# A change to a kernel

A Trainium2 kernel in Tile. Each change is traced through the code before it is run; then its result is given, and at the end why.

## The inputs

From the reference program:

~~~python
kernel_name = 'mk_perceiver_d1_seqx_r2_e246e9'
~~~

The reference program's inputs, by name, type and shape:

~~~text
x: float32 [8, 64, 512]
ctx_1024: float32 [8, 1601, 512]
L0_xattn_Wq: float32 [512, 512]
L0_xattn_bq: float32 [512]
L0_xattn_Wk: float32 [512, 512]
L0_xattn_bk: float32 [512]
L0_xattn_Wv: float32 [512, 512]
L0_xattn_bv: float32 [512]
L0_xattn_Wo: float32 [512, 512]
L0_xattn_bo: float32 [512]
L0_attn_Wk: float32 [512, 64]
L0_attn_Wv: float32 [512, 64]
L0_attn_Wq: float32 [8, 512, 64]
L0_attn_Wp: float32 [512, 512]
L0_attn_bp: float32 [512]
L0_ffn_rW: float32 [512, 8]
L0_ffn_rb: float32 [8]
L0_ffn_W1: float32 [8, 512, 2048]
L0_ffn_b1: float32 [8, 2048]
L0_ffn_W2: float32 [8, 2048, 512]
L0_ffn_b2: float32 [8, 512]
L0_ffn_sW1: float32 [2, 512, 2048]
L0_ffn_sb1: float32 [2, 2048]
L0_ffn_sW2: float32 [2, 2048, 512]
L0_ffn_sb2: float32 [2, 512]
~~~

## The kernel

This version passes the check below. Parts that the changes do not touch are left out, as marked.

~~~python
from contextlib import ExitStack, nullcontext
import numpy as np
import concourse.bass as bass
import concourse.tile as tile
from concourse import mybir
from concourse.masks import make_identity
from concourse._compat import with_exitstack
F32 = mybir.dt.float32
U32 = mybir.dt.uint32
I32 = mybir.dt.int32
AF = mybir.ActivationFunctionType
ALU = mybir.AluOpType
AX = mybir.AxisListType
PSUM = bass.MemoryType.PSUM
P = 128
B, SQ, E = 8, 64, 512
SKV = 1601
NT = B * SQ
NTT = NT // P
NC = E // P
H1, HD1 = 16, 32
NG = H1 // 4
# ... lines 23 to 27 left out
NHC = HID // P
NQ = 4
QW = HID // NQ
QC = NHC // NQ
EPS = 1e-5
NEG = -1e30
SEC = 512
NSEC = SKV // SEC
TAIL = SKV - NSEC * SEC
HF = SEC // 2
# ... lines 38 to 42 left out
class Plan:
    def __init__(self):
        self.units, self.others, self.now = [], [], 0.0
    def add(self, length, fn):
        self.units.append((self.now, fn))
        self.now += length
    def at(self, time, fn):
        self.others.append((time, len(self.others), fn))
    def emit(self):
        todo = sorted(self.others, key=lambda o: o[:2])
        for time, fn in self.units:
            while todo and todo[0][0] <= time:
                todo.pop(0)[2]()
# ... lines 56 to 58 left out
class InOrder:
    def __init__(self, tc, engine):
        self.tc, self.engine, self.last = tc, engine, None
    def bind(self):
        self.last = False
    def __getattr__(self, name):
        def ask(*args, **kw):
            with self.tc.issue_after(self.last.ins) if self.last else nullcontext():
                ins = getattr(self.engine, name)(*args, **kw)
            if self.last is not None:
                self.last = ins
            return ins
        return ask
@with_exitstack
def perceiver_kernel(
    ctx: ExitStack,
    tc: tile.TileContext,
    x, ctxT, wqT, wkT, wvT, woT, bq, bk, bv, bo,
# ... lines 77 to 79 left out
):
    nc = tc.nc
    act = InOrder(tc, nc.scalar)
    def pool(name, bufs, **kw):
        return ctx.enter_context(tc.tile_pool(name=name, bufs=bufs, **kw))
    const = pool("const", 1)
    big = pool("big", 1)
    w8p = pool("w8", 14)
    atp = pool("at", 5)
    npp = pool("np", 7)
    snp = pool("sn", 2)
    tlp = pool("tl", 2)
# ... lines 92 to 100 left out
    dram = pool("slots", 1, space=bass.MemoryType.DRAM)
    def w8(name):
        return w8p.tile([P, NC, 512], F32, tag="w8", name=name)
    def at4(name):
        return atp.tile([P, 1024], F32, tag="at", name=name)
    def np2(name):
        return npp.tile([P, 512], F32, tag="np", name=name)
    def sd(name):
        return sdp.tile([P, 512], F32, tag="sd", name=name)
    def psa(name):
        return ps_a.tile([P, 512], F32, tag="a", name=name)
    psx = psa
    def tiles(n):
        return [(t, min(P, n - t * P)) for t in range((n + P - 1) // P)]
    secs = [(b, k) for b in range(B) for k in range(NSEC)]
    def load_w(src, name, eng=None, chunks=1):
        t = w8(name)
        k = NC // chunks
        for c in range(0, NC, k):
            (eng or nc.sync).dma_start(
                out=t[:, c : c + k, :],
                in_=src[c * P : (c + k) * P, :].rearrange("(c p) f -> p c f", p=P),
            )
        return t
    cxs = {}
    def load_cx(i, chunks=1):
        b, k = secs[i]
        cxs[i] = w8("cx")
        n = NC // chunks
        for c in range(0, NC, n):
            nc.sync.dma_start(
                out=cxs[i][:, c : c + n, :],
                in_=ctxT[b, c * P : (c + n) * P, k * SEC : (k + 1) * SEC].rearrange(
# ... lines 134 to 139 stand in the diff
        for f in range(0, 512, n):
            nc.sync.dma_start(
                out=cxs[0][:, c, f : f + n], in_=ctxT[0, c * P : (c + 1) * P, f : f + n]
            )
            nc.scalar.dma_start(
                out=wk[:, c, f : f + n], in_=wkT[c * P : (c + 1) * P, f : f + n]
            )
    def bias_cols(src, n, name):
        t = const.tile([P, n], F32, name=name)
        nc.gpsimd.dma_start(out=t, in_=src)
        return t
    def bias_row(src, n, name):
        t = const.tile([P, n], F32, name=name)
# ... lines 153 to 158 stand in the diff
        nc.sync.dma_start(out=res[:, tt, :], in_=x[tt * P : (tt + 1) * P, :])
    wq = load_w(wqT, "wq", nc.scalar)
    bq_t = bias_cols(bq, NC, "bq_t")
    bo_t = sd("bo_t")
    def load_small(src, name):
        t = const.tile([P, NC, src.shape[1]], F32, name=name)
        nc.gpsimd.dma_start(out=t, in_=src.rearrange("(c p) f -> p c f", p=P))
        return t
    ident = const.tile([P, P], F32, name="ident")
    make_identity(nc, ident)
    eps_t = const.tile([P, 1], F32, name="eps_t")
    nc.vector.memset(eps_t, EPS)
    one_t = const.tile([P, 1], F32, name="one_t")
    nc.vector.memset(one_t, 1.0)
    ones = const.tile([P, P], F32, name="ones")
    nc.vector.memset(ones, 1.0)
    ps = psa("ps_one")
    for _ in range(9):
        nc.tensor.matmul(ps[:, :P], ones, ones, start=True, stop=True)
    qT = big.tile([P, NG, NT], F32, name="qT")
    mask = const.tile([P, 1, SQ], F32, name="mask")
    nc.gpsimd.memset(mask, 0.0)
    for j in range(2):
        m = mask[j * SQ : (j + 1) * SQ, 0, :]
        nc.gpsimd.affine_select(
            out=m, in_=m, compare_op=ALU.is_ge, fill=NEG, base=0,
# ... lines 185 to 201 left out
    xs = dram.tile([ROWS, E], F32, name="xs")
    ys_d = dram.tile([TOT + 1, E], F32, name="ys_d")
    yo_d = dram.tile([P + 1, E], F32, name="yo_d")
    xn_d = dram.tile([NTT, P, E], F32, name="xn_d")
    def clear():
        zero = np2("zero")
        nc.gpsimd.memset(zero, 0.0)
        clear.done = nc.gpsimd.dma_start(
            out=xs.rearrange("(n p) e -> p n e", p=P),
            in_=zero.rearrange("p (o e) -> p o e", o=1).to_broadcast([P, ROWS // P, E]),
# ... lines 212 to 214 left out
    class Norm:
# ... lines 216 to 222 left out
        def factors(self):
            self.rs = lnp.tile([P, 1], F32, name="ln_rs")
            act.activation(self.rs, self.mv[:, 1:2], AF.Sqrt, bias=eps_t)
            nc.vector.reciprocal(self.rs, self.rs)
            self.nb = lnp.tile([P, 1], F32, name="ln_nb")
            nc.vector.scalar_tensor_tensor(
                self.nb, self.mv[:, 0:1], -1.0, self.rs, ALU.mult, ALU.mult
            )
        def apply(self, xn):
            act.activation(
                xn, res[:, self.tt, :], AF.Identity, bias=self.nb, scale=self.rs
            )
    def transposed(dst, xn):
        pt = psx("pt").rearrange("p (c t) -> p c t", c=NC)
        for c in range(NC):
            nc.tensor.transpose(pt[:, c, :], xn[:, c * P : (c + 1) * P], ident)
        act.copy(dst, pt)
    def cols(t):
        return t.rearrange("p (c t) -> p c t", c=NC)
    plan = Plan()
    FULL = 3.43
    PROD = FULL / 2
    kTs, vs, attn = {}, {}, {}
    wkp, wvp = {}, {}
    def weight_parts(w, name):
        parts = {"a11": w[:, 0:2, 0:256], "a12": w[:, 2:4, 0:256],
                 "a21": w[:, 0:2, 256:512], "a22": w[:, 2:4, 256:512]}
        t = w8(name).rearrange("p k (c f) -> p k c f", c=2)
        for k in range(4):
            parts[f"s{k + 1}"] = t[:, k]
        for d, a, b, op in (("s1", "a21", "a22", ALU.add), ("s2", "s1", "a11", ALU.subtract),
# ... lines 254 to 264 stand in the diff
            t = w8("tx").rearrange("p k (c s) -> p k c s", c=2)
            tparts[i] = right_parts(cx) | {f"t{n + 1}": t[:, n] for n in range(4)}
        d, a, b = RIGHT[k]
        p = tparts[i]
        context_part.last = nc.gpsimd.tensor_tensor(p[d], p[a], p[b], ALU.subtract)
    ORDER = (("A", "a11", "b11"), ("C", "a12", "b21"), ("A", "s2", "t2"), ("B", "s1", "t1"),
             ("A", "s3", "t3"), ("B", "s4", "b22"), ("A", "a22", "t4"))
    def multiply(ps, w, x, keys, first=True, last=True):
        for k in range(ps.shape[1]):
            for c in range(2):
                l, r = (w, x) if keys else (x, w)
                nc.tensor.matmul(
                    ps[:, k, :], l[:, c, k * P : (k + 1) * P], r[:, c, :],
# ... lines 278 to 284 stand in the diff
            if not keys or half is None:
                if scale is None:
                    act.copy(dst, src)
                else:
                    act.activation(dst, src, AF.Copy, scale=scale)
                return
            for k in range(2):
                g = 2 * half + k
                act.activation(
                    dst[:, k], src[:, k], AF.Identity, bias=bias[:, g : g + 1],
                    scale=1.0 if scale is None else scale,
                )
        def join(dst, ps):
            if scale is None:
                nc.vector.tensor_tensor(dst, ps, dst, ALU.add)
            else:
                products.join = nc.vector.scalar_tensor_tensor(
                    dst, ps, scale, dst, ALU.mult, ALU.add
                )
# ... lines 304 to 321 stand in the diff
                join(st[0, 0], ps)
            elif n == 2:
                copy(st[0, 1], ps, 0)
# ... lines 325 to 331 stand in the diff
                join(st[0, 1], ps)
            else:
                copy(st[1, 0], ps, 1)
        return [lambda n=n: unit(n) for n in range(len(ORDER))]
    def first_keys():
        kTs[0] = w8("kT")
        ps = [psa("ps_k0") for _ in range(NG)]
        for c in range(NC):
            n = 256 if c == 0 else 512
            for f in range(0, 512, n):
                for g in range(NG):
                    nc.tensor.matmul(
                        ps[g][:, f : f + n], wk[:, c, g * P : (g + 1) * P],
                        cxs[0][:, c, f : f + n],
                        start=c == 0 and f == 0, stop=c == NC - 1, skip_group_check=True,
                    )
        for g in range(NG):
            act.activation(kTs[0][:, g, :], ps[g], AF.Identity, bias=bk_t[:, g : g + 1])
    def plain_values(cx, dst, w):
        ps = psa("ps_v0")
        for c in range(NC):
# ... lines 353 to 408 stand in the diff
            return tails[b, "k"], tails.get((b, "v")), TAIL
        i, k = b * NSEC + t // (SEC // P), t % (SEC // P)
        v = vs[i][:, k, :] if i in vs else None
        return kTs[i][:, :, k * P : (k + 1) * P], v, P
    def first_rows(tt):
        if tt == 0:
            first_rows.x = w8("xnT0")
        xn = sd("xn0")
        norm = Norm(tt)
        norm.stats()
        norm.factors()
        norm.apply(xn)
        transposed(first_rows.x[:, :, tt * P : (tt + 1) * P], xn)
        cxs["q"] = first_rows.x
    def add_bo(tt):
        with tc.issue_after(context_part.last.ins):
            nc.gpsimd.tensor_add(res[:, tt, :], res[:, tt, :], bo_t)
    wqp = {}
    Q_SCALE = float(1.0 / np.sqrt(HD1))
    def weigh_bq():
        nc.vector.tensor_scalar_mul(bqs_t, bq_t, Q_SCALE)
    bqs_t = const.tile([P, NC], F32, name="bqs_t")
    totals = {}
    parts = {}
    UNITS = [range(t, min(t + 2, per)) for t in range(0, per, 2)]
    def width(u):
        return len(UNITS[u]) * NG * SQ
    def score(b, u):
        n = len(UNITS[u])
        ps = parts[b, u] = [
            psa("ps_s")[:, : width(u)].rearrange("p (k g q) -> p k g q", k=n, g=NG)
            for _ in range(4)
        ]
        for k, t in enumerate(UNITS[u]):
            kT, _, w = tile_of(b, t)
            halves = [slice(0, w)] if w % 64 else [slice(o, o + 64) for o in range(0, w, 64)]
            for g in range(NG):
                for j in range(4):
                    rows = slice(32 * j, 32 * j + 32)
                    for h in halves:
                        nc.tensor.matmul(
                            ps[j][h, k, g, :], kT[rows, g, h], qT[rows, g, b * SQ : (b + 1) * SQ],
                            start=True, stop=True, skip_group_check=True,
                        )
    def convert(b, u, j):
        w, n, k = tile_of(b, UNITS[u][0])[2], width(u), len(UNITS[u])
        r = j // 2
        if j % 2 == 0:
            attn[b, u, r] = at4("at")
        at = attn[b, u, r]
        pos = at[:w, (j % 2) * n : (j % 2 + 1) * n]
        ps = parts[b, u][j][:w].rearrange("p k g q -> p (k g q)")
        neg = np2("neg")[:w, :n]
        act.activation(neg, ps, AF.Relu, scale=-1.0)
        act.activation(pos, ps, AF.Relu)
        act.activation(neg, neg, AF.Identity, bias=one_t[:w])
# ... lines 465 to 468 left out
        if u == 0 and r == 0:
            totals[b] = totp.tile([P, 2, 2, NG * SQ], F32, name="tot")
        tot = totals[b][:w, r]
        at = at[:w, : 2 * n].rearrange("p (j k c) -> p j k c", j=2, k=k)
        if u == 0:
            nc.gpsimd.tensor_add(tot, at[:, :, 0], at[:, :, 1])
        else:
            for i in range(k):
                nc.gpsimd.tensor_add(tot, tot, at[:, :, i])
    accs = {}
    def weigh(b, u):
        n = len(UNITS[u])
        if u == 0:
            accs[b] = ps_o.tile([P, NG, SQ], F32, tag="o", name="ps_o")
        at = [
            attn.pop((b, u, r))[:, : 2 * width(u)].rearrange(
                "p (j k g q) -> p j k g q", j=2, k=n, g=NG
# ... lines 486 to 488 left out
        for k, t in enumerate(UNITS[u]):
            _, v, w = tile_of(b, t)
            for g in range(NG):
                for j in range(4):
                    nc.tensor.matmul(
                        accs[b][32 * j : 32 * j + 32, g, :],
                        v[:w, (4 * g + j) * 32 : (4 * g + j + 1) * 32],
                        at[j // 2][:w, j % 2, k, g, :],
                        start=t == 0 and g == 0, stop=t == per - 1, skip_group_check=True,
                    )
        if u == len(UNITS) - 1:
            acc = accs.pop(b)
            accs[b] = accp.tile([P, NG, SQ], F32, name="o_sb")
            act.copy(accs[b], acc)
    ctT = {}
    recs = {}
    def sums(b):
        ps = psx("ps_sum")[:, : 4 * SQ]
        a = totals.pop(b)
        for j in range(4):
            nc.tensor.matmul(
                ps[32 * j : 32 * j + 32], ones[:, 0:32], a[:, j // 2, j % 2, :],
                start=True, stop=True, skip_group_check=True,
            )
        recs[b] = accp.tile([P, NG, SQ], F32, name="rec")
        act.copy(recs[b], ps.rearrange("p (g q) -> p g q", g=NG))
        sums.last = nc.vector.reciprocal(recs[b], recs[b])
    def finish(b):
        rec = recs.pop(b)
        if b % 2 == 0:
            ctT[b // 2] = sd("ctT")
        dst = cols(ctT[b // 2])[:, :, (b % 2) * SQ : (b % 2 + 1) * SQ]
        nc.gpsimd.tensor_mul(rec, accs.pop(b), rec)
        nc.gpsimd.tensor_tensor(
            dst, rec, bv_t.rearrange("p (g o) -> p g o", o=1).to_broadcast([P, NG, SQ]), ALU.add,
# ... lines 524 to 528 left out
    def chain(tt):
        st = {}
        halves = [slice(bb * SQ, (bb + 1) * SQ) for bb in range(2)]
        def project():
            ps = psx("ps_wo")
            c, wo = cols(ctT.pop(tt)), st.pop("wo")
            for g in range(NG):
                nc.tensor.matmul(ps, c[:, g, :], wo[:, g, :], start=g == 0, stop=g == NG - 1)
# ... lines 537 to 541 left out
        def apply():
# ... lines 543 to 553 left out
            st["wq"] = load_w(aWq, "awq")
        def turn():
            st["x"] = cols(sd("xnT_a"))
            transposed(st["x"], st.pop("xn"))
        def keys():
            ps = psx("ps_akv")[:, :P]
            wkv = st.pop("wkv")
            for k in range(2):
                cols_k = slice(k * HD2, (k + 1) * HD2)
                for c in range(NC):
                    for half in halves:
                        l, r = wkv[:, c, cols_k], st["x"][:, c, half]
                        if k:
                            l, r = r, l
                        nc.tensor.matmul(
                            ps[half, cols_k], l, r, start=c == 0, stop=c == NC - 1,
                            skip_group_check=True,
                        )
            st["kv"] = qhp.tile([P, P], F32, name="akv")
            act.copy(st["kv"], ps)
        def queries():
            ps = psx("ps_aq").rearrange("p (h q) -> p h q", h=H2)
            wq = st.pop("wq")
            for h in range(H2):
                for c in range(NC):
                    for half in halves:
                        nc.tensor.matmul(
                            ps[half, h, :], wq[:, c, h * HD2 : (h + 1) * HD2],
                            st["x"][:, c, half], start=c == 0, stop=c == NC - 1,
                            skip_group_check=True,
                        )
            st["qh"] = qhp.tile([P, H2, SQ], F32, name="aqh")
            act.mul(st["qh"], ps, float(E ** -0.5))
            st["wp"] = load_w(aWp, "awp")
        def scores():
            shape = [P, 2 * NP2, SQ]
            ps = [
                psx("ps_as")[:, : NP2 * SQ].rearrange("p (n s) -> p n s", s=SQ) for _ in halves
            ]
            for p in range(NP2):
                for bb, half in enumerate(halves):
                    nc.tensor.matmul(
# ... lines 596 to 598 left out
                        start=True, stop=True, skip_group_check=True,
# ... lines 600 to 608 left out
            nc.vector.tensor_tensor(s, s, mx.to_broadcast(shape), ALU.subtract)
# ... lines 610 to 617 left out
        def flip():
            pt = cols(psx("pt_s"))
            for p in range(NP2):
                for bb, half in enumerate(halves):
                    nc.tensor.matmul(
                        pt[half, p, :], st["s"][:, bb * NP2 + p, :], ident,
                        start=True, stop=True, skip_group_check=True,
                    )
            st["aT"] = sd("aT")
            act.copy(st["aT"], pt.rearrange("p a r -> p (a r)"))
        def values():
            po = psx("po_a")
            aT = st.pop("aT")
            for half in halves:
                nc.tensor.matmul(
                    po[half], st["kv"][half, HD2:], aT[half],
                    start=True, stop=True, skip_group_check=True,
                )
            po = po.rearrange("p (a j q) -> p a j q", a=NP2, j=2)
            st["oT"] = cols(sd("oT"))
            for half in halves:
                for j in range(2):
                    act.copy(
                        st["oT"][j * HD2 : (j + 1) * HD2, :, half], po[half, :, j, :]
                    )
        def output():
            ps = psx("ps_ap")
            o, wp = st.pop("oT"), st.pop("wp")
# ... lines 646 to 655 left out
        def rows():
            if tt == 0:
                shared_x["x"] = w8("xnT")
            transposed(shared_x["x"][:, :, tt * P : (tt + 1) * P], xns[tt])
            if tt < NTT - 1:
                xns.pop(tt)
# ... lines 662 to 672 left out
        return [start], [
            (project, 2), (factors, 2), (apply, 2), (turn, 0.5), (keys, 1), (queries, 1),
            (scores, 1), (exps, 2), (flip, 2), (values, 1),
            (output, 1), (factors, 2), (apply2, 2), (rows, 0.5), (gate, 1),
        ]
    def load_quarter(which, a, bb, e, q):
        if which == 0:
            w1t = w8("w1t")
# ... lines 681 to 687 left out
        w2t = w8("w2t")
        load_quarter.last = nc.sync.dma_start(
# ... lines 690 to 693 left out
    def room(n, name):
        if n == NC * 512:
            return w8(name).rearrange("p k f -> p (k f)")
        return at4(name) if n == 1024 else np2(name)[:, :n]
    class Halves:
# ... lines 699 to 701 left out
        def start(self):
            self.x = right_parts(self.source(), self.n)
            t = room(4 * self.n, "xt").rearrange("p (k c s) -> p k c s", k=4, c=2)
            self.x |= {f"t{n + 1}": t[:, n] for n in range(4)}
            for d, a, b in RIGHT:
                nc.vector.tensor_tensor(self.x[d], self.x[a], self.x[b], ALU.subtract)
        def load(self, k, q):
            self.w[k, q] = weight_parts(self.weights(k, q), f"sw{k}")
        def hidden(self, q):
            st = {}
            hf = self.n // 2
            def gelu(f, r, src=None):
                for k in range(2):
                    nc.scalar.activation(
                        st[f, r][:, k], (st[f, r] if src is None else src)[:, k], AF.Gelu,
                        bias=self.bias(q * QC + 2 * f + k),
                    )
            def join(f, r, ps):
                self.joined = nc.vector.tensor_tensor(st[f, r], ps, st[f, r], ALU.add)
                gelu(f, r)
            def unit(n):
                bank, a, b = ORDER[n]
                if n == 0:
                    h = self.h[q] = room(4 * self.n, "hq").rearrange("p (k s) -> p k s", k=4)
                    for f in range(2):
                        for r in range(2):
                            st[f, r] = h[:, 2 * f : 2 * f + 2, r * hf : (r + 1) * hf]
                fresh = bank not in st
                if fresh:
                    st[bank] = psa("ps_hh")[:, : 2 * hf].rearrange("p (k n) -> p k n", k=2)
                ps = st[bank]
                multiply(ps, self.w[0, q][a], self.x[b], True, first=fresh)
                if n in (0, 2, 3):
                    nc.scalar.copy(st[{0: (0, 0), 2: (0, 1), 3: (1, 1)}[n]], ps)
                elif n == 6:
                    gelu(1, 0, ps)
                else:
                    join(*{1: (0, 0), 4: (1, 1), 5: (0, 1)}[n], ps)
            return [lambda n=n: unit(n) for n in range(len(ORDER))]
        def combine(self, qs):
# ... lines 742 to 744 left out
            for k, q in enumerate(qs):
                p = self.right[q] = right_parts(self.h[q], self.n)
                t = pair()
                p |= {"t1": t[:, 0], "t2": t[:, 1], "t3": p["b12"], "t4": t4[:, k]}
            with tc.issue_after(self.joined.ins):
                for part in (RIGHT[:2], RIGHT[2:]):
                    for q in qs:
                        p = self.right[q]
                        for d, a, b in part:
                            nc.vector.tensor_tensor(p[d], p[a], p[b], ALU.subtract)
        def rows(self, i):
# ... lines 756 to 758 left out
            def unit(n):
                bank, a, b = ORDER[n]
                fresh = bank not in st
                if fresh:
                    st[bank] = psa("ps_hr")[:, : tt * 256].rearrange("p (k n) -> p k n", k=tt)
                ps = st[bank]
                if n == 0:
                    self.combine(qs)
                for q in qs:
                    multiply(
                        ps, self.w[1, q][a], self.right[q][b], False,
                        first=fresh and q == qs[0], last=q == qs[-1],
# ... lines 771 to 774 left out
        def units(self):
            todo = []
            for i, qs in enumerate(self.passes):
                first = [self.hidden(q) for q in qs]
                if self.n == SEC:
# ... lines 780 to 782 left out
                def begin(i=i, qs=qs, fn=first[0]):
                    with tc.issue_after(self.joined.ins) if i else nullcontext():
# ... lines 785 to 789 left out
                todo += [begin] + first[1:] + self.rows(i)
            return todo
    class SharedHalves(Halves):
        def __init__(self, e, qs, t0=0, n=SEC, store=False):
# ... lines 794 to 799 left out
        def bias(self, hc):
            return b1_t[:, self.e, hc : hc + 1]
        def put(self, i, n, f, r, ps):
            tt = self.n // 2 // P
            fs = slice(f * 256, (f + 1) * 256)
            y = res[:, self.t0 + r * tt : self.t0 + (r + 1) * tt, fs]
            for k in ((0, 1) if self.store and n == len(ORDER) - 1 else (slice(0, tt),)):
# ... lines 807 to 811 left out
            if n < NTT:
                with tc.issue_after(added.ins):
                    for j in range(2):
                        join_answer(back.pop((n, j)), n, j)
            for f, r, at_n in ((0, 0, 3), (1, 1, 4), (0, 1, 5), (1, 0, 6)):
                if n == at_n:
                    for k, queue in enumerate((nc.sync, nc.scalar)):
                        tt = 2 * r + k
                        fs = slice(f * 256, (f + 1) * 256)
# ... lines 821 to 824 left out
    def banks(n):
        return [psa("y") for k in range(n)]
    def first_load(k, q):
        w0[k, q] = load_quarter(k, sW1, sW2, 0, q)
    def first_hidden(hc):
        q, r = hc // QC, hc % QC
        if r == 0:
            h0[q] = w8("hTq")
        ps = psa("ps_h0")
        for c in range(NC):
            nc.tensor.matmul(
                ps[:, :N0], w0[0, q][:, c, r * P : (r + 1) * P], shared_x["x"][:, c, :N0],
                start=c == 0, stop=c == NC - 1,
            )
        act.activation(h0[q][:, r, :N0], ps[:, :N0], AF.Gelu, bias=b1_t[:, 0, hc : hc + 1])
    def first_second(hc):
        q, r = hc // QC, hc % QC
        if hc == 0:
            y0.extend(banks(NTT - 1))
        for tt in range(NTT - 1):
            y = y0[tt]
            nc.tensor.matmul(
                y, h0[q][:, r, tt * P : (tt + 1) * P], w0[1, q][:, r, :],
                start=hc == 0, stop=hc == N1 - 1,
            )
            if hc == N1 - 1:
                nc.vector.scalar_tensor_tensor(
                    res[:, tt, :], y, 1.0 / NSH, res[:, tt, :], ALU.mult, ALU.add
                )
    SPT = SEC // P
    tiles_in = [(b, t) for b in range(B) for t in range(per)]
    there = {}
    for i, (b, k) in enumerate(secs):
# ... lines 858 to 877 stand in the diff
                plan.add(PROD, u)
            for u in products("q", True, wqp, qT, Q_SCALE, bqs_t):
                plan.add(PROD, u)
            asked = plan.now
            for n in range(4):
                plan.at(asked - 9.0 + 1.5 * n, lambda n=n: context_part(0, n))
            for u in values0[2:]:
                plan.add(PROD, u)
            for tt in range(NTT):
                plan.at(plan.now + 4.0 * tt, lambda tt=tt: add_bo(tt))
            plan.add(0.0, act.bind)
        else:
            for u in products(i, True):
                plan.add(PROD, u)
            there[i] = plan.now
            for u in products(i, False):
                plan.add(PROD, u)
        last = len(plan.units)
        if i + 1 < len(secs):
            start = plan.now - 14 * PROD
            if i == 0:
                plan.at(0.1, lambda: load_cx(1))
                for n in range(4):
                    plan.at(plan.now - 8.0 + 2.0 * n, lambda n=n: context_part(1, n))
            else:
                plan.at(start + 0.1, lambda i=i: load_cx(i + 1))
# ... lines 904 to 913 stand in the diff
    nu = len(UNITS)
    place = [b * per + UNITS[u][0] for b, u in units]
    lag = max(
        there[b * NSEC + UNITS[u][-1] // SPT] - n * step
        for (b, u), n in zip(units, place) if u < nu - 1
    ) + 1.5
    lag = max(lag, 8 * FULL - 2 * step)
    when = [max(lag + n * step, asked + 1.0 + 0.8 * n * step) for n in place]
    wide = [len(UNITS[u]) for _, u in units]
    weighed = [t + (n + 1.5) * step for t, n in zip(when, wide)]
    weighed[-1] = when[-1] + 11.0
    def begin(u):
        score(*units[u])
        convert(*units[u], 0)
    for u, time in enumerate(when):
        plan.at(weighed[u], lambda u=u: weigh(*units[u]))
        plan.at(time, lambda u=u: begin(u))
        for j in range(1, 4):
# ... lines 932 to 937 stand in the diff
            b = 2 * tt + bb
            last = (b + 1) * nu - 1
            done = weighed[last]
            plan.at(min(when[last] + 2.4 * step, done), lambda b=b: sums(b))
            plan.at(done + 1.0, lambda b=b: finish(b))
        pre, steps = chain(tt)
        for fn in pre:
            plan.at(done - 10.0, fn)
        time = done + 1.0
        for fn, wide in steps:
            time += gap * (wide if tt < NTT - 1 else min(wide, 1))
            if fn in asks and tt < NTT - 1:
                time = min(t for t in when if t >= time - 8.0) + 6.0
            plan.at(time, fn)
    plan.at(end - 40.0, lambda: first_load(0, 0))
    plan.at(end - 20.0, lambda: first_load(0, 1))
    order = [("h", hc) for hc in range(QC)]
    for hc in range(QC, N1):
        order += [("h", hc), ("y", hc - QC)]
    order += [("y", hc) for hc in range(N1 - QC, N1)]
    loads = [(1, 0), (1, 1)]
    for k, (kind, hc) in enumerate(order):
        if k % 4 == 0 and k // 4 < len(loads):
            plan.add(0.0, lambda a=loads[k // 4]: first_load(*a))
        if kind == "h":
            plan.add(FULL * N0 / 512, lambda hc=hc: first_hidden(hc))
        else:
            plan.add(FULL * N0 / 512, lambda hc=hc: first_second(hc))
    REST = range(NQ // 2, NQ)
    for e in range(NSH):
        blk = SharedHalves(e, REST, 0, 2 * P)
        if e == 0:
            def fetch(blk=blk):
                with tc.issue_after(sums.last.ins):
# ... lines 972 to 974 left out
            plan.at(weighed[-1] + 1.5, fetch)
        plan.add(0.0, blk.start)
        for k, u in enumerate(blk.units()):
            plan.add(PROD / 2 if k < 2 * len(ORDER) else PROD, u)
# ... lines 979 to 1004 left out
    def probabilities(top):
        nc.vector.tensor_tensor(
            pr, top[:, :, 0:2], top[:, :, 0:1].to_broadcast([P, NTT, 2]), ALU.subtract
# ... lines 1008 to 1022 left out
    def route():
# ... lines 1024 to 1027 left out
        before = gp.tile([P, NTT + 1, NEXP], F32, name="before")
# ... lines 1029 to 1035 left out
        nc.vector.scalar_tensor_tensor(key, count, float(NEXP), iota, ALU.mult, ALU.subtract)
# ... lines 1037 to 1054 left out
        nc.vector.tensor_tensor(over, cnt_k, cap_t, ALU.subtract)
# ... lines 1056 to 1064 left out
        nc.vector.scalar_tensor_tensor(
            far_k, upto[:, 0:NEXP], float(P), cap_t, ALU.mult, ALU.subtract
# ... lines 1067 to 1100 left out
        for tt in range(NTT):
            for j in range(2):
# ... lines 1103 to 1107 left out
                for other in puts:
                    tc.declare_no_dep(put.ins, other.ins, reason="rows of different slots")
                whole(put, [clear.done], "the zeroes come first")
                puts.append(put)
    def weigh_biases():
# ... lines 1113 to 1116 left out
        for tt in range(NTT):
            nc.tensor.transpose(pw[:NE, tt, :], wt[:, tt, :], ident)
# ... lines 1119 to 1123 left out
    def whole(ins, others, reason):
        sync = mybir.DependencyInfo(mybir.DependencyClass.Sync, mybir.DependencyReason.DATA)
        for other in others:
            tc.add_manual_dep(ins.ins, other.ins.name, sync, reason=reason)
    def add_bias(tt):
        wT, b2_t = second_biases
        ps = psx("ps_b2")
# ... lines 1131 to 1135 left out
    class Shared:
# ... lines 1137 to 1147 left out
        def bias(self, hc):
            return b1_t[:, self.e, hc : hc + 1]
        def second(self, hc, hT):
            first, last = hc == self.hcs[0], hc == self.hcs[-1]
# ... lines 1152 to 1154 left out
            for k, tt in enumerate(self.tts):
                y = self.y[k]
                nc.tensor.matmul(
                    y, hT[:, k * P : (k + 1) * P], w2t[:, hc % QC, :], start=first, stop=last
                )
                if last:
# ... lines 1161 to 1165 left out
    class Routed:
        def __init__(self, e, r0, n, dst, o0):
            self.e, self.r0, self.n, self.dst, self.o0 = e, r0, n, dst, o0
# ... lines 1169 to 1173 left out
        def known(self):
            if self.b1e is None:
                if callable(self.e):
# ... lines 1177 to 1187 left out
        def start(self):
            self.x = at4("xgT").rearrange("p (c n) -> p c n", c=NC)
            for s, w in self.parts:
                xg = sd("xg")
                got = nc.gpsimd.dma_start(out=xg[:w], in_=self.source(s, w))
                if isinstance(self.r0, int):
                    whole(got, puts, "rows of all slots")
                pt = cols(psx("pt_x"))
                for c in range(NC):
                    nc.tensor.transpose(pt[:, c, :w], xg[:w, c * P : (c + 1) * P], ident[:w, :w])
                nc.vector.tensor_copy(self.x[:, :, s : s + w], pt[:, :, :w])
            self.x = self.x[:, :, : self.n]
        def bias(self, hc):
            return self.b1e[:, 0, hc : hc + 1]
        def answer(self, s, w, src):
            yo = sd("yo")
            nc.vector.tensor_copy(yo[:w], src)
            nc.gpsimd.dma_start(out=self.dst[self.o0 + s : self.o0 + s + w, :], in_=yo[:w])
        def second(self, hc, hT):
            first, last = hc == 0, hc == NHC - 1
# ... lines 1208 to 1210 left out
            if self.whole:
                for k, (s, w) in enumerate(self.parts):
                    nc.tensor.matmul(
                        self.y[k], hT[:, s : s + w], w2t, start=first, stop=last
                    )
                    if last:
# ... lines 1217 to 1219 left out
            for d in range(NC):
                nc.tensor.matmul(
                    y[d // 2][:, d % 2, :], w2t[:, d * P : (d + 1) * P], hT[:, : self.n],
                    start=first and d % 2 == 0, stop=last, skip_group_check=True,
                )
            if last:
                self.yT = at4("yT")[:, : NC * self.n].rearrange("p (c n) -> p c n", c=NC)
# ... lines 1227 to 1229 left out
        def turn(self):
            for s, w in self.parts:
                pt = ps_o.tile([P, NC, P], F32, tag="o", name="pt_y")
                for d in range(NC):
                    nc.tensor.transpose(pt[:w, d, :], self.yT[:, d, s : s + w], ident)
                self.answer(s, w, pt[:w].rearrange("p c d -> p (c d)"))
    class RoutedHalves(Halves):
# ... lines 1237 to 1242 left out
        def weights(self, k, q):
            with tc.issue_after(load_quarter.last.ins):
                self.of.known()
            return load_quarter(k, W1, W2, self.of.e, q)
        def bias(self, hc):
            return self.of.bias(hc)
        def put(self, i, n, f, r, ps):
            if i == 0 and n == 0:
                self.y = [sd("yo") for _ in range(2)]
# ... lines 1252 to 1256 left out
            if i == len(self.passes) - 1 and n >= 5:
                o = self.of.o0 + r * P
                nc.gpsimd.dma_start(out=self.of.dst[o : o + P, :], in_=self.y[r])
    later = []
    def run(blocks, at=None):
        pending = None
        for n, blk in enumerate(blocks):
            if isinstance(blk, Halves):
                if n == 0:
                    blk.start()
                units = blk.units()
                for k, fn in enumerate(units):
# ... lines 1269 to 1272 left out
                    if at and (n, k) in at:
                        at[n, k]()
                    if k == 3:
                        while later:
                            later.pop(0)()
                    if k == len(units) - 3 and n + 1 < len(blocks):
                        blocks[n + 1].start()
                continue
            for k, hc in enumerate(blk.hcs):
# ... lines 1282 to 1285 left out
                ph = psa("ps_h")
# ... lines 1287 to 1291 left out
                hT = np2("hT")
                nc.scalar.activation(hT[:, : blk.n], ph[:, : blk.n], AF.Gelu, bias=blk.bias(hc))
# ... lines 1294 to 1296 left out
                if at and (n, k) in at:
                    at[n, k]()
                if k == 3:
                    while later:
                        later.pop(0)()
# ... lines 1302 to 1305 left out
        while later:
            later.pop(0)()
# ... lines 1308 to 1312 left out
    def gather(src, idx, tt, j):
        g = sd("g") if j else np2("g")
# ... lines 1315 to 1324 left out
    def gather_all():
# ... lines 1326 to 1328 left out
        with tc.issue_after(asked.ins):
# ... lines 1330 to 1341 left out
    run(
# ... lines 1343 to 1351 left out
        at={
            (0, 0): routing,
            (3, 6): lambda: probabilities(tops.pop()),
# ... lines 1355 to 1373 left out
        nc.vector.tensor_single_scalar(ix, left, float(P), op=ALU.is_lt)
# ... lines 1375 to 1383 left out
def kernel(**inputs):
# ... lines 1385 to 1390 left out
    arrays = {
        "x": a["x"].reshape(NT, E),
        "ctxT": a["ctx_1024"].transpose(0, 2, 1),
# ... lines 1394 to 1403 left out
        "aWq": a["L0_attn_Wq"].transpose(1, 0, 2).reshape(E, H2 * HD2),
# ... lines 1405 to 1427 left out
    args.append(nc.dram_tensor("out_dram", (NT, E), F32, kind="ExternalOutput").ap())
# ... lines 1429 to 1431 left out
    return r.results[0]["out_dram"].reshape(B, SQ, E)
~~~

## The check

Each version is built for the chip and then run in the instruction-level simulator with its race detector on. The run must end, and the outputs must be finite and agree with the reference within bounds. A version can fail by a data race, a semaphore race, a deadlock, NaN or inf, wrong values, a read of memory that it has not written, or a refusal by the build. The simulator fills memory that was never written with NaN and refuses most reads of bytes that still belong to an earlier tile. Tile gives a tile its slot at its first write; tiles of one tag take their slots in the order in which the code first writes them, while other ready work may be reordered; a deadlock over slots is found when the kernel is built.

## Change 1, to the kernel above

~~~diff
--- before.py
+++ after.py
@@ -134,6 +134,22 @@
                     "(c p) s -> p c s", p=P
                 ),
             )
+    def right_parts(x, n=SEC):
+        return {"b11": x[:, 0:2, 0 : n // 2], "b12": x[:, 0:2, n // 2 : n],
+                "b21": x[:, 2:4, 0 : n // 2], "b22": x[:, 2:4, n // 2 : n]}
+    ROUND = TAIL - 1
+    NQB = B // 2
+    def load_tails(h):
+        t = w8("cxt")
+        cxs["t", h] = t[:, :, 0:256]
+        for k in range(NQB):
+            nc.sync.dma_start(
+                out=t[:, :, k * ROUND : (k + 1) * ROUND],
+                in_=ctxT[h * NQB + k, :, NSEC * SEC : SKV - 1].rearrange("(c p) s -> p c s", p=P),
+            )
+        tparts["t", h] = right_parts(t, 256) | {
+            f"t{n + 1}": t[:, n, 256:512].rearrange("p (c s) -> p c s", c=2) for n in range(4)
+        }
     cxs[0], wk = w8("cx"), w8("wk")
     for c in range(NC):
         n = 256 if c == 0 else 512
@@ -153,6 +169,8 @@
         nc.gpsimd.dma_start(out=t, in_=src.partition_broadcast(P))
         return t
     bk_t = bias_cols(bk, NC, "bk_t")
+    tparts = {}
+    load_tails(0)
     wv = load_w(wvT, "wv", nc.scalar)
     res = big.tile([P, NTT, E], F32, name="res")
     for tt in range(NTT):
@@ -254,11 +272,7 @@
                             ("s3", "a11", "a21", ALU.subtract), ("s4", "a12", "s2", ALU.subtract)):
             nc.vector.tensor_tensor(parts[d], parts[a], parts[b], op)
         return parts
-    def right_parts(x, n=SEC):
-        return {"b11": x[:, 0:2, 0 : n // 2], "b12": x[:, 0:2, n // 2 : n],
-                "b21": x[:, 2:4, 0 : n // 2], "b22": x[:, 2:4, n // 2 : n]}
     RIGHT = (("t1", "b12", "b11"), ("t2", "b22", "t1"), ("t3", "b22", "b12"), ("t4", "b21", "t2"))
-    tparts = {}
     def context_part(i, k):
         if k == 0:
             cx = cxs[i]
@@ -278,7 +292,7 @@
                     start=first and k == 0 and c == 0, stop=last and c == 1,
                     skip_group_check=True,
                 )
-    def products(i, keys, w=None, dst=None, scale=None, bias=bk_t):
+    def products(i, keys, w=None, dst=None, scale=None, bias=bk_t, hf=HF, fit=lambda ps: ps):
         st = {}
         w = (wkp if keys else wvp) if w is None else w
         def copy(dst, src, half):
@@ -304,18 +318,26 @@
         def unit(n):
             bank, a, b = ORDER[n]
             if n == 0:
-                t = dst
+                t = dst() if callable(dst) else dst
                 if t is None:
                     t = (kTs if keys else vs)[i] = w8("kT" if keys else "v")
+                kt = hf // P
                 for f in range(2):
                     for r in range(2):
-                        st[f, r] = t[:, 2 * f : 2 * f + 2, r * HF : (r + 1) * HF] if keys else \
-                            t[:, 2 * r : 2 * r + 2, f * 256 : (f + 1) * 256]
+                        if not keys:
+                            st[f, r] = t[:, kt * r : kt * r + kt, f * 256 : (f + 1) * 256]
+                        elif hf == HF:
+                            st[f, r] = t[:, 2 * f : 2 * f + 2, r * HF : (r + 1) * HF]
+                        else:
+                            st[f, r] = t[:, 2 * f : 2 * f + 2, 2 * r : 2 * r + 2, 0:ROUND]
             fresh = bank not in st
             if fresh:
-                st[bank] = psa("ps_k" if keys else "ps_v").rearrange("p (k n) -> p k n", k=2)
+                st[bank] = psa("ps_k" if keys else "ps_v")[:, : 2 * hf].rearrange(
+                    "p (k n) -> p k n", n=hf if keys else 256
+                )
             ps = st[bank]
             multiply(ps, w[a], tparts[i][b], keys, first=fresh)
+            ps = fit(ps)
             if n == 0:
                 copy(st[0, 0], ps, 0)
             elif n == 1:
@@ -325,7 +347,10 @@
             elif n == 3:
                 copy(st[1, 1], ps, None)
             elif n == 4:
-                u3 = snp.tile([P, 2, 256], F32, tag="sn", name="u3")
+                u3 = snp.tile([P, 512], F32, tag="sn", name="u3")[:, : 2 * hf].rearrange(
+                    "p (k n) -> p k n", n=hf if keys else 256
+                )
+                u3 = fit(u3)
                 copy(u3, ps, 1)
                 nc.gpsimd.tensor_add(st[1, 1], st[1, 1], u3)
             elif n == 5:
@@ -353,56 +378,78 @@
             nc.tensor.matmul(ps[:w], cx[:, c, :], wv[:, c, :], start=c == 0, stop=c == NC - 1)
         act.copy(dst, ps[:w])
     tails = {}
-    ROUND = TAIL - 1
-    odd_x = const.tile([P, NC, B], F32, name="odd_x")
+    odd_x = const.tile([P, NC, 32], F32, name="odd_x")
+    nc.vector.memset(odd_x, 0.0)
     for c in range(NC):
         nc.gpsimd.dma_start(
-            out=odd_x[:, c, :],
+            out=odd_x[:, c, 0:B],
             in_=ctxT[:, c * P : (c + 1) * P, SKV - 1 : SKV].rearrange("b p s -> p (b s)"),
         )
-    odd_v = const.tile([B, E], F32, name="odd_v")
+    odd_k = const.tile([P, NG, B], F32, name="odd_k")
+    vt_d = dram.tile([B, TAIL, E], F32, name="vt_d")
     nc.gpsimd.dma_start(out=bo_t, in_=bo.partition_broadcast(P))
     bv_t = bias_cols(bv, NC, "bv_t")
     rb_t = bias_row(rb, NEXP, "rb_t")
     rw_t = load_small(rW, "rw_t")
     b1_t = const.tile([P, NSH, NHC], F32, name="b1_t")
     nc.gpsimd.dma_start(out=b1_t, in_=sb1)
-    def load_tail(b):
-        cx = tails[b, "x"] = tlp.tile([P, NC, 2 * TAIL], F32, name="cxt", bufs=1)
-        for k in range(2):
-            nc.sync.dma_start(
-                out=cx[:, :, k * ROUND : (k + 1) * ROUND],
-                in_=ctxT[b + k, :, NSEC * SEC : SKV - 1].rearrange("(c p) s -> p c s", p=P),
-            )
-        nc.gpsimd.tensor_copy(cx[:, :, 2 * ROUND :], odd_x[:, :, b : b + 2])
-    def tail_keys(b):
-        kT = tlp.tile([P, NG, 2, TAIL], F32, name="kTt")
-        cx = tails[b, "x"]
+    def odd_rows():
+        ps = psa("ps_odd")
+        for c in range(NC):
+            for j in range(4):
+                w = (wk, wv)[j // 2]
+                nc.tensor.matmul(
+                    ps[32 * j : 32 * j + 32, 0:256], odd_x[:, c, :],
+                    w[:, c, (j % 2) * 256 : (j % 2 + 1) * 256],
+                    start=c == 0, stop=c == NC - 1, skip_group_check=True,
+                )
+        rows = [np2("odd") for _ in range(2)]
+        for j in range(4):
+            act.copy(
+                rows[j // 2][0:B, (j % 2) * 256 : (j % 2 + 1) * 256], ps[32 * j : 32 * j + B, 0:256]
+            )
+        nc.scalar.dma_start(
+            out=vt_d[:, ROUND:TAIL, :].rearrange("b o e -> b (o e)"), in_=rows[1][0:B, :]
+        )
+        pt = psa("pt_odd")[:, : NG * B].rearrange("p (g b) -> p g b", g=NG)
         for g in range(NG):
-            ps = psa("ps_kt")[:, : 2 * TAIL]
-            for c in range(NC):
-                nc.tensor.matmul(
-                    ps, wk[:, c, g * P : (g + 1) * P], cx[:, c, :], start=c == 0, stop=c == NC - 1
-                )
-            for s in (slice(0, ROUND), slice(ROUND, TAIL)):
-                act.activation(
-                    kT[:, g, :, s],
-                    ps[:, 2 * s.start : 2 * s.stop].rearrange("p (k s) -> p k s", k=2),
-                    AF.Identity, bias=bk_t[:, g : g + 1],
-                )
-        for k in range(2):
-            tails[b + k, "k"] = kT[:, :, k, :]
-    def tail_values(b):
-        x = tails[b, "x"]
-        ps = psa("ps_vt")
-        for c in range(NC):
-            nc.tensor.matmul(
-                ps, x[:, c, 0 : 2 * ROUND], wv[:, c, :], start=c == 0, stop=c == NC - 1
-            )
-        for k in range(2):
-            v = tails[b + k, "v"] = tlp.tile([P, E], F32, name="vt")
-            act.copy(v[:ROUND], ps[k * ROUND : (k + 1) * ROUND])
-            nc.gpsimd.dma_start(out=v[ROUND:TAIL, :], in_=odd_v[b + k : b + k + 1, :])
+            nc.tensor.transpose(pt[:, g, :], rows[0][0:B, g * P : (g + 1) * P], ident[0:B, 0:B])
+        for g in range(NG):
+            act.activation(odd_k[:, g, :], pt[:, g, :], AF.Identity, bias=bk_t[:, g : g + 1])
+    def tail_parts(h):
+        p = tparts["t", h]
+        for d, a, b in RIGHT:
+            nc.gpsimd.tensor_tensor(p[d], p[a], p[b], ALU.subtract)
+    def tail_products(h):
+        def keys():
+            kT = tlp.tile([P, NG, NQB, TAIL], F32, name="kTt", bufs=1)
+            nc.gpsimd.tensor_copy(
+                kT[:, :, :, ROUND:TAIL].rearrange("p g b o -> p g (b o)"),
+                odd_k[:, :, h * NQB : (h + 1) * NQB],
+            )
+            for k in range(NQB):
+                tails[h * NQB + k, "k"] = kT[:, :, k, :]
+            return kT
+        def values():
+            v = tails["v", h] = at4("vh").rearrange("p (k e) -> p k e", k=2)
+            return v
+        ku = products(
+            ("t", h), True, dst=keys, hf=P,
+            fit=lambda ps: ps.rearrange("p k (b s) -> p k b s", s=ROUND),
+        )
+        vu = products(("t", h), False, dst=values, hf=P)
+        def last():
+            vu[-1]()
+            v = tails.pop(("v", h))
+            for k in range(NQB):
+                nc.sync.dma_start(
+                    out=vt_d[h * NQB + k, 0:ROUND, :],
+                    in_=v[(k % 2) * ROUND : (k % 2 + 1) * ROUND, k // 2, :],
+                )
+        return ku[:2] + vu[:2] + ku[2:] + vu[2:-1] + [last]
+    def load_vt(b):
+        tails[b, "v"] = tlp.tile([P, E], F32, name="vt")
+        nc.sync.dma_start(out=tails[b, "v"][0:TAIL, :], in_=vt_d[b])
     per = NSEC * SEC // P + 1
     def tile_of(b, t):
         if t == per - 1:
@@ -858,20 +905,20 @@
         if i == 0:
             plan.add(4 * FULL, first_keys)
             there[i] = plan.now
-            plan.at(0.05, lambda: (load_tail(0), weigh_bq(), wqp.update(weight_parts(wq, "sq"))))
-            plan.add(FULL, lambda: plain_values(odd_x, odd_v, B))
-            plan.add(FULL, lambda: tail_keys(0))
-            plan.add(FULL, lambda: tail_values(0))
+            def early():
+                tail_parts(0)
+                wkp.update(weight_parts(wk, "sk"))
+                wvp.update(weight_parts(wv, "sv"))
+                weigh_bq()
+                wqp.update(weight_parts(wq, "sq"))
+            plan.at(0.05, early)
+            plan.add(2.0, odd_rows)
+            for u in tail_products(0):
+                plan.add(PROD / 2, u)
             for tt in range(NTT):
                 plan.add(0.5, lambda tt=tt: first_rows(tt))
             for n in range(4):
                 plan.at(plan.now + 0.01 * n, lambda n=n: context_part("q", n))
-            def sums_of_weights(to, w, name):
-                with tc.issue_after(products.join.ins):
-                    to.update(weight_parts(w, name))
-            plan.at(plan.now + 3.5 * PROD, lambda: sums_of_weights(wvp, wv, "sv"))
-            plan.at(plan.now + 7.5 * PROD, lambda: sums_of_weights(wkp, wk, "sk"))
-            wvp.update({"a11": wv[:, 0:2, 0:256], "a12": wv[:, 2:4, 0:256]})
             tparts[0] = right_parts(cxs[0])
             values0 = products(0, False)
             for u in values0[:2]:
@@ -904,10 +951,11 @@
                 for n in range(4):
                     plan.at(plan.now - (6.5 - 1.5 * n) * PROD, lambda i=i, n=n: context_part(i + 1, n))
         if k == NSEC - 1:
-            if b % 2 == 0 and b:
-                plan.at(plan.now - 20.0, lambda b=b: load_tail(b))
-                plan.add(FULL, lambda b=b: tail_keys(b))
-                plan.add(FULL, lambda b=b: tail_values(b))
+            if b == NQB:
+                plan.at(plan.now - 30.0, lambda: load_tails(1))
+                plan.at(plan.now - 15.0, lambda: tail_parts(1))
+                for u in tail_products(1):
+                    plan.add(PROD / 2, u)
     end = plan.now
     step = (end - 14.0) / len(tiles_in)
     units = [(b, u) for b in range(B) for u in range(len(UNITS))]
@@ -932,6 +980,8 @@
             plan.at(time + 0.25 * j * wide[u] * step, lambda u=u, j=j: convert(*units[u], j))
         if u == 3 * nu:
             plan.at(time, clear)
+        if units[u][1] == nu - 1:
+            plan.at(time, lambda b=units[u][0]: load_vt(b))
     for tt in range(NTT):
         gap = 5.0 if tt < NTT - 1 else 3.2
         for bb in range(2):
~~~

### Trace

1. The hunks in order.
 - h1: `right_parts` moves up; `ROUND`=64 and `NQB`=4 are set; `load_tails(h)` takes a `w8` tile `cxt` (tag `w8`, 14 slots).
 - h2: `tparts` is created early and `load_tails(0)` is called.
 - h3 and h4: the old definitions go; `products` gains `hf` and `fit`.
 - h5: `dst` may be callable; `st`, the banks and `u3` get shapes from `hf`.
 - h6: `odd_x` widens to 32 columns; `odd_k`, DRAM `vt_d`, `odd_rows`, `tail_parts`, `tail_products` and `load_vt` replace the per-pair tail code.
 - h7 to h9: the plan is rewired. All weight sums come at 0.05, the second tail group falls at b=4, and `load_vt` runs at each last unit.

2. Constants. SKV=1601 and NSEC=3, so TAIL=65 and ROUND=64. Four batches of 64 columns fill 0:256 of `cxt`. `right_parts(t, 256)` gives `b11` as chunks 0:2, columns 0:128, and `b12` as columns 128:256. Each t-part is `t[:, n, 256:512]` seen as [P,2,128]. The data half is written by four DMAs and the other half by `tail_parts`. Within `RIGHT`, `t1` precedes `t2`, and `t2` precedes `t4`. No part is read before its write.

3. Keys through `products` with hf=128. The bank is `[:, :256]` with n=128, so k=2. `multiply` uses stationary `w[:, c, k*P:...]` of 128 columns and a moving operand of 128 columns.
 - Does k=1, c=0 without `start` pick up old data? The first matmul clears the bits of the whole bank, as the Trainium skill's PSUM page states, so k=1 overwrites. Closed.
 - `fit` makes [P,2,2,64] after the matmuls, and `st[f,r]` is `t[:, 2f:2f+2, 2r:2r+2, 0:64]`, the same shape. r=0 holds columns 0:128, which are batches 0 and 1, matching `2*r:2*r+2`.
 - `u3` goes through the same `fit`, and its GpSimd add has SBUF operands only.

4. Values with hf=128. n=256 gives k=1, so `ps.shape[1]`=1. The stationary is `x[:, c, 0:128]` and the moving operand `w[:, c, :]` has 256 columns. kt=1, so `st[f,r]` is `t[:, r:r+1, f*256:...]` of [P,1,256] in `vh` [P,2,512]. Row r*128+s belongs to batch 2r+s//64. The store reads `v[(k%2)*64:..., k//2, :]`: k=0 gives partitions 0:64 of row 0, k=3 gives 64:128 of row 1. This agrees.

5. Old calls. HF=256 gives `2*hf`=512, k=2 and kt=2, so the shapes equal the former ones. `qT` enters as `dst`; `callable` would mislead only if a tile object had a call method, which nothing printed suggests.

6. `odd_rows`. `odd_x` is set to zero whole, then columns 0:8 are loaded, so the 32-column stationary is fully written. Outputs sit at partitions 32j in 0:256, one quadrant each. Can four interleaved `start` groups in one bank hurt each other? The PSUM page says groups in different quadrants of one bank are independent. Closed.
 - j=0,1 use `wk` and j=2,3 use `wv`, halves 0 and 1, landing in `rows[0]` and `rows[1]` at the matching columns.
 - ScalarE copies only 8 partitions from 32j to 0, and the later reads use `0:B`.
 - Transposes of [8,128] with `ident[0:8,0:8]` write [128,8] each, all float32. Bias `bk_t[:, g]` is added once, into `odd_k`.

7. The 65th key. `kT[:, :, :, 64:65]` rearranged as "p g (b o)" merges a size-1 axis with unequal strides. Would the build refuse it? The retained `odd_x` load merges "(b s)" with s=1 and a large b stride, the same form. The copy is [P,4,4] from `odd_k[:, :, h*4:(h+1)*4]`, both SBUF. The products write only 0:64, so no column is doubled or missed.

8. `vt_d`. Row 64 of all batches is written in `odd_rows`, and rows 0:64 in `last`. `load_vt(b)` reads all 65 rows. These are DRAM pool tile accesses, whose order Tile's access history supplies; no no-dependency declaration covers this tile.
 - Is the writer emitted before the reader? i=0 takes about 54 time units (13.7 + 2 + 12 + 2 + 24) and each section 24, so i=14 (b=4, k=2) ends near 390 and its tails near 402. With `end` near 618, `step` is near 5.8 and `lag` near 45.
 - Last unit of b=0: 45+12·5.8=115, after group 0 (about 28). Last unit of b=4: 45+64·5.8=416, after 402. `lag` skips tail units, but this margin of 14 holds.

9. `load_vt` against `weigh` and `begin`. `weigh` of a last unit comes about 14 after its `load_vt` (11 for batch 7), so `tails[b,"v"]` exists. `score` ignores v, and `.get` covers the missing name. Two `vt` slots with loads about 75 apart suffice. Rows 0:65 are exactly those read by `v[:w]`.

10. `kTt` has one slot. Group 1 first writes near 391; the last reader of group 0 is `score(3, 6)` near 45+51·5.8=341, earlier in the code. The wait is met without help from later work.

11. `at` slots (5). Before the tail units at 392 to 402, ordinary full units hold at most four tiles; `vh` makes five. The busy spot where a short last unit overlaps its neighbours (five live) lies near 347 and near 422, outside the interval. It fits by this estimate.

12. `w8` slots (14). At the start: cx, wk, cxt, wv, wq, kT, sk, sv, sq, cx1, xnT0, tx(q), v0, tx0 is 14 even if `cxt` were kept, and `cxt` is released by `tail_products(0)`. tx1 comes at now−8, just after `asked` (now−8.6), when wq, sq, xnT0 and tx(q) are finished.
 - Near 380: four weight tiles, two cx, two tx, kT14, v14, kT13, v13, cxt and xnT make 14. Chain 1 may add one or two; its loads are partly left out. A fifteenth would wait for kT13 or v13, freed by `score` and `weigh`, which need no later `w8` tile. That is a stall, not a printed cycle.

13. PSUM tag `a`. The interleaving `ku[:2] + vu[:2] + ku[2:]` keeps kA and vA open, plus kB from ku3 to ku5. A `score` landing there makes seven. The size of `ps_a` is left out. If one is short, score waits for kB, which ku5's vector join frees. ku5's matmuls use bank B and need neither `u3` nor the ACT copies ordered behind `convert`. No cycle follows.

14. Weight sums at 0.05. `wkp`, `wvp` and `wqp` are filled before the tail units run, since the `at` entry precedes the unit at 13.7. The removed partial `wvp.update` is covered by the full dictionary, and `context_part.last` is still set before `add_bo`.

15. Space. Per partition `cxt` in `tlp` (2080 bytes) and `odd_v` (2048) go. `kTt` is 4160 bytes once against 2080 twice. `odd_x` grows by 384 and `odd_k` adds 128. The total falls.

16. Weighing. No certain fault was met. The riskiest new access is the `load_vt` read of `vt_d` written by two DMA queues; it is closed by `dram.tile`, whose dependencies are tracked, and by step 8's emission order. The remaining doubt is slots in `w8` and `ps_a` near the second tail group. The forecast is a pass.

Verdict before the run: it passes the check (chance of passing: 77 in 100).

### Result

The version passed the check.

## Why change 1 passed

A near version produced NaN or inf:

~~~text
NonfiniteError: vt_d_199 has 32768 nan elements, 98.46153846153847%
~~~

From that version to this one:

~~~diff
--- before.py
+++ after.py
@@ -982,5 +982,5 @@
             plan.at(time, clear)
         if units[u][1] == nu - 1:
-            plan.at(time - 20.0, lambda b=units[u][0]: load_vt(b))
+            plan.at(time, lambda b=units[u][0]: load_vt(b))
     for tt in range(NTT):
         gap = 5.0 if tt < NTT - 1 else 3.2
~~~

The easiest place to break is the read of `vt_d` in `load_vt`. Nothing in the code orders it after the stores in `last` except the position at which the plan calls it: Tile derives dependencies from the accesses as they are traced, so a read traced before the write does not wait for that write.

The stores for batches 4 to 7 are emitted by the last of 14 tail units of `PROD / 2`. Section 14 ends at 389.9, so that unit starts at 401.0. The last score unit of batch 4 has `time` = 44.8 + 64·5.807 = 416.4. `plan.at(time, lambda b=units[u][0]: load_vt(b))` therefore stands 15.4 plan units behind the store.

The near version used `time - 20.0`, or 396.4: after section 14, but before `last`. Its message fits: 32768 = 64·512 elements, 64 of 65 rows of one batch, are NaN. The row that is not NaN fits row 64, which `odd_rows` stores early. The message does not name the batch; batch 4 is likely, because batch 0 would still load at 94.5, after 27.7, and batch 5 at 471.9.

On a chip. No chip run of this version is shown, and a pass in the simulator leaves that open.

The trace in hindsight. The forecast was right, and step 8 decided it: 416 against 402 is the margin that the near version's 20.0 uses up.

Step 1 miscounts the hunks: "h6: `odd_x` widens" is the seventh, and "h7 to h9: the plan is rewired" is the eighth to tenth. Step 11's "tail units at 392 to 402" should begin at 389.9; its `vh` does start at 391.6, so the slot count stands. Step 10's "near 391" for the first write of `kTt` should likewise be 389.9, because `keys` is called by the first tail unit; that is still well after 341.

Steps 12 and 13 rested on left-out lines (chain loads, the size of `ps_a`), and step 5 on an unseen tile class. The pass settles these doubts for the build and simulator: no slot deadlock and no refusal. No second fault was named.

To carry over. When a change passes data through a DRAM tile and schedules the load by a plan time, compute the emission time of the last store and of each load. A load traced before its store does not wait for it and, where nothing wrote those bytes earlier, reads unwritten memory.
